# A change to a kernel

A Trainium2 kernel in Tile for eight cores. Each change is traced through the code before it is run; then its result is given, and at the end why.

## The inputs

The reference program's inputs, by name, type and shape, before any split over the cores:

~~~text
x: bfloat16 [4, 512, 512]
ctx_1024: bfloat16 [4, 512, 256]
g_xattn: bfloat16 [1]
g_ffn: bfloat16 [1]
L0_xattn_Wq: bfloat16 [128, 256]
L0_xattn_bq: bfloat16 [128]
L0_xattn_Wk: bfloat16 [128, 256]
L0_xattn_bk: bfloat16 [128]
L0_ffn_Wg_s: bfloat16 [512, 352]
L0_ffn_Wu_s: bfloat16 [512, 352]
L0_ffn_Wd_s: bfloat16 [352, 512]
L0_ffn_Wg: bfloat16 [8, 512, 352]
L0_ffn_Wu: bfloat16 [8, 512, 352]
L0_ffn_Wd: bfloat16 [8, 352, 512]
L0_ffn_Wr: bfloat16 [512, 8]
L0_ffn_br: bfloat16 [8]
L0_ffn_rb: bfloat16 [8]
~~~

## The kernel

This version passes the check below.

~~~python
from concourse import bass, mybir
from concourse.libnrt import PhysicalAddress, get_dma_mask_from_physical, logical_to_physical_core_id
F32 = mybir.dt.float32
BF16 = mybir.dt.bfloat16
F16 = mybir.dt.float16
U32 = mybir.dt.uint32
I32 = mybir.dt.int32
AF = mybir.ActivationFunctionType
ALU = mybir.AluOpType
AX = mybir.AxisListType
EN = mybir.EngineType
E = 8
H = 352
D = 512
HB = (0, 128, 224)
C = 256
PAD = 768
def input_shard_spec():
    return {
        "x": (("core_a", "core_b"), "hbm", None),
        "ctx_1024": (("core_a", "core_b"), None, None),
    }
def rank_in_chip(arm):
    return arm.logical % 8
def root_of(arm):
    phys = logical_to_physical_core_id(arm.logical - arm.logical % 8, arm.node_id_4, trn_type="TRN2")
    return PhysicalAddress.from_phys(phys, node_id=arm.node_id_4), get_dma_mask_from_physical(arm.pa.phys, phys)
def kernel(tc, ins, outs):
    nc = tc.nc
    out = outs[0]
    with (
        tc.sbuf_pool(name="const", bufs=1) as cp,
        tc.sbuf_pool(name="w", bufs=1) as wp,
        tc.sbuf_pool(name="big", bufs=1) as bp,
        tc.sbuf_pool(name="work", bufs=3) as kp,
        tc.psum_pool(name="ps", bufs=1) as pp,
    ):
        ctxs = [bp.tile([128, 2, 256], BF16, name=f"ctxs{i}") for i in range(2)]
        ctx_v = ins["ctx_1024"][0].rearrange("(t p) c -> p t c", p=128)
        nc.sync.dma_start(out=ctxs[0][:], in_=ctx_v[:, 0:2, :])
        nc.scalar.dma_start(out=ctxs[1][:], in_=ctx_v[:, 2:4, :])
        nc.scalar.preload_act_table_set("natural_log_exp_and_others")
        xs = bp.tile([128, 2, 512], BF16, name="xs")
        nc.sync.dma_start(out=xs[:], in_=ins["x"][0].rearrange("(t p) n -> p t n", p=128))
        wqk = [cp.tile([128, 256], BF16, name=f"wqk{i}") for i in range(2)]
        nc.scalar.dma_start(out=wqk[1][:], in_=ins["L0_xattn_Wk"][:, :])
        nc.sync.dma_start(out=wqk[0][:], in_=ins["L0_xattn_Wq"][:, :])
        ident = cp.tile([128, 128], BF16, name="ident")
        nc.gpsimd.memset(ident[:], 0.0)
        nc.gpsimd.affine_select(out=ident[:], in_=ident[:], compare_op=ALU.not_equal, fill=1.0, base=0, pattern=[[-1, 128]], channel_multiplier=1)
        bqk = cp.tile([128, 2], BF16, name="bqk")
        gg = cp.tile([128, 2], BF16, name="gg")
        nc.sync.dma_start(out=bqk[:, 1:2], in_=ins["L0_xattn_bk"][:].rearrange("(p o) -> p o", o=1))
        nc.sync.dma_start(out=bqk[:, 0:1], in_=ins["L0_xattn_bq"][:].rearrange("(p o) -> p o", o=1))
        nc.sync.dma_start(out=gg[:, 0:1], in_=ins["g_xattn"][:].unsqueeze(0).broadcast_to([128, 1]))
        nc.gpsimd.dma_start(out=gg[:, 1:2], in_=ins["g_ffn"][:].unsqueeze(0).broadcast_to([128, 1]))
        wr = cp.tile([128, 4, E], BF16, name="wr")
        nc.gpsimd.dma_start(out=wr[:], in_=ins["L0_ffn_Wr"][:, :].rearrange("(k p) e -> p k e", p=128))
        rbias = cp.tile([1, 2, E], BF16, name="rbias")
        nc.gpsimd.dma_start(out=rbias[:, 0, :], in_=ins["L0_ffn_br"][:].unsqueeze(0))
        nc.gpsimd.dma_start(out=rbias[:, 1, :], in_=ins["L0_ffn_rb"][:].unsqueeze(0))
        junk = cp.tile([128, 512], BF16, name="junk")
        nc.vector.memset(junk[:], 0.0)
        epsc = cp.tile([128, 1], F32, name="epsc")
        nc.vector.memset(epsc[:], 1e-5)
        ones = cp.tile([128, 128], BF16, name="ones")
        nc.vector.memset(ones[:], 1.0)
        iota8 = cp.tile([128, 4, E], F32, name="iota8")
        nc.gpsimd.iota(iota8[:], pattern=[[0, 4], [1, E]], base=0, channel_multiplier=0, allow_small_or_imprecise_dtypes=True)
        iotap = cp.tile([128, 512], F16, name="iotap")
        nc.gpsimd.iota(iotap[:], pattern=[[1, 512]], base=1, channel_multiplier=0, allow_small_or_imprecise_dtypes=True)
        info = cp.tile([1, 24], I32, name="info")
        for i, v in enumerate((1, C, 3, 2)):
            nc.gpsimd.memset(info[0:1, 16 + i:17 + i], v)
        pb = cp.tile([128, 2, 16], F32, name="pb")
        nc.gpsimd.memset(pb[:], 0.0)
        iota1 = cp.tile([128, C], BF16, name="iota1")
        nc.gpsimd.iota(iota1[:], pattern=[[1, C]], base=1, channel_multiplier=0, allow_small_or_imprecise_dtypes=True)
        upper = cp.tile([128, 128], BF16, name="upper")
        nc.gpsimd.affine_select(out=upper[:], in_=ones[:], compare_op=ALU.is_ge, fill=0.0, base=0, pattern=[[1, 128]], channel_multiplier=-1)
        wgs, wus, wds = [], [], []
        for e in range(E + 1):
            if e == 0:
                g_, u_, d_ = (ins[f"L0_ffn_W{c}_s"][:, :] for c in "gud")
            else:
                g_, u_, d_ = (ins[f"L0_ffn_W{c}"][e - 1] for c in "gud")
            wg = wp.tile([128, 4, H], BF16, name=f"wg{e}")
            wu = wp.tile([128, 4, H], BF16, name=f"wu{e}")
            wd = wp.tile([128, 3, D], BF16, name=f"wd{e}")
            nc.sync.dma_start(out=wg[:], in_=g_.rearrange("(k p) h -> p k h", p=128))
            nc.sync.dma_start(out=wu[:], in_=u_.rearrange("(k p) h -> p k h", p=128))
            nc.gpsimd.memset(wd[0:32, 2, :], 0.0)
            nc.sync.dma_start(out=wd[:, 0:2, :], in_=d_[0:256].rearrange("(k p) h -> p k h", p=128))
            nc.sync.dma_start(out=wd[32:128, 2, :], in_=d_[256:352])
            wgs.append(wg)
            wus.append(wu)
            wds.append(wd)
        tg = cp.tile([128, 2], F32, name="tg")
        eg = cp.tile([128, 2], F32, name="eg")
        bqkf = cp.tile([128, 2], F32, name="bqkf")
        x1 = [bp.tile([128, 512], F32, name=f"x1{l}") for l in range(2)]
        xb = [bp.tile([128, 512], BF16, name=f"xb{l}") for l in range(2)]
        xbT = bp.tile([128, 2, 4, 128], BF16, name="xbT")
        with tc.manual_schedule(engines={EN.PE, EN.DVE, EN.Activation}):
            wj = pp.tile([128, 512], F32, name="wj", tag="s1")
            def spin(n, cols=128, w=wj):
                for _ in range(n):
                    nc.tensor.matmul(w[:, 0:cols], lhsT=junk[:, 0:128], rhs=junk[:, 0:cols], start=True, stop=True)
            ctp = [pp.tile([128, 512], BF16, name=f"ctp{c}", tag="UG"[c]) for c in range(2)]
            ctxT = [bp.tile([128, 512], BF16, name=f"ctxT{c}") for c in range(2)]
            st1 = cp.tile([128, 2, 6], F32, name="st1")
            mv1 = cp.tile([128, 2, 2], F32, name="mv1")
            rs1 = cp.tile([128, 2], F32, name="rs1")
            nb1 = cp.tile([128, 1], F32, name="nb1")
            def ctx_flip(t, c):
                nc.tensor.transpose(ctp[c][:, t * 128:(t + 1) * 128], ctxs[t // 2][:, t % 2, c * 128:(c + 1) * 128], ident[:])
            spin(4, 512)
            spin(2)
            ctx_flip(0, 0)
            ctx_flip(1, 0)
            ctx_flip(0, 1)
            ctx_flip(1, 1)
            ctx_flip(2, 0)
            ctx_flip(3, 0)
            nc.vector.tensor_copy(out=ctxT[0][:], in_=ctp[0][:])
            ctx_flip(2, 1)
            ctx_flip(3, 1)
            nc.scalar.copy(out=ctxT[1][:], in_=ctp[1][:])
            nc.vector.bn_stats(out=st1[:, 0, :], in_=xs[:, 0, :])
            spin(5)
            wtp = pp.tile([128, 2, 2, 128], BF16, name="wtp", tag="s0")
            wqkT = cp.tile([128, 2, 2, 128], BF16, name="wqkT")
            for w in (1, 0):
                for c in range(2):
                    nc.tensor.transpose(wtp[:, w, c, :], wqk[w][:, c * 128:(c + 1) * 128], ident[:])
            nc.vector.tensor_copy(out=wqkT[:], in_=wtp[:])
            nc.vector.tensor_copy(out=bqkf[:], in_=bqk[:])
            nc.vector.tensor_scalar(out=tg[:, 0:1], in0=gg[:, 0:1], scalar1=40.0, scalar2=None, op0=ALU.min)
            spin(4)
            nc.vector.bn_stats(out=st1[:, 1, :], in_=xs[:, 1, :])
            for l in range(2):
                nc.vector.bn_aggr(out=mv1[:, l, :], in_=st1[:, l, :])
            nc.scalar.activation(out=rs1[:], in_=mv1[:, :, 1], func=AF.Ln, bias=epsc[:])
            nc.scalar.activation(out=rs1[:], in_=rs1[:], func=AF.Exp, scale=-0.5)
            nc.scalar.activation(out=eg[:, 0:1], in_=tg[:, 0:1], func=AF.Exp, scale=2.0)
            q = [bp.tile([128, 512], BF16, name=f"q{w}") for w in range(2)]
            for w in (1, 0):
                qp = pp.tile([128, 512], F32, name=f"qp{w}", tag=f"s{2 + w}")
                for c in range(2):
                    nc.tensor.matmul(qp[:], lhsT=wqkT[:, w, c, :], rhs=ctxT[c][:], start=(c == 0), stop=(c == 1))
                if w == 0:
                    nc.vector.tensor_scalar(out=q[0][:], in0=qp[:], scalar1=bqkf[:, 0:1], scalar2=None, op0=ALU.add)
                else:
                    nc.scalar.activation(out=q[1][:], in_=qp[:], func=AF.Identity, bias=bqkf[:, 1:2])
            xn = [bp.tile([128, 512], BF16, name=f"xn{l}") for l in range(2)]
            xnT = [bp.tile([128, 4, 128], BF16, name=f"xnT{l}") for l in range(2)]
            nc.vector.tensor_scalar(out=nb1[:], in0=mv1[:, 1, 0:1], scalar1=rs1[:, 1:2], scalar2=-1.0, op0=ALU.mult, op1=ALU.mult)
            spin(4)
            nc.scalar.activation(out=xn[1][:], in_=xs[:, 1, :], func=AF.Identity, scale=rs1[:, 1:2], bias=nb1[:])
            nc.vector.tensor_scalar(out=xn[0][:], in0=xs[:, 0, :], scalar1=mv1[:, 0, 0:1], scalar2=rs1[:, 0:1], op0=ALU.subtract, op1=ALU.mult)
            xm = []
            st2 = cp.tile([128, 2, 4, 6], F32, name="st2")
            def gate(i):
                nc.vector.tensor_scalar(out=eg[:, i:i + 1], in0=eg[:, i:i + 1], scalar1=1.0, scalar2=None, op0=ALU.add)
                nc.vector.reciprocal(out=eg[:, i:i + 1], in_=eg[:, i:i + 1])
                nc.vector.tensor_scalar(out=tg[:, i:i + 1], in0=eg[:, i:i + 1], scalar1=-2.0, scalar2=1.0, op0=ALU.mult, op1=ALU.add)
            eps, nmx, pes, zs, dgs, pts = {}, {}, {}, {}, {}, {}
            def energy(t):
                eps[t] = pp.tile([128, 512], F32, name="ep", tag=("s0", "s1", "U", "s0")[t])
                nc.tensor.matmul(eps[t][:], lhsT=q[0][:, t * 128:(t + 1) * 128], rhs=q[1][:], start=True, stop=True)
            def top(t):
                nmx[t] = kp.tile([128, 1], F32, name="nmx")
                nc.vector.reduce_max(out=nmx[t][:], in_=eps[t][:], axis=AX.X, negate=True)
            def expo(t):
                pes[t] = kp.tile([128, 512], BF16, name="pe")
                zs[t] = kp.tile([128, 1], F32, name="z")
                nc.scalar.activation(out=pes[t][:], in_=eps[t][:], func=AF.Exp, bias=nmx[t][:], accum_out=zs[t][:])
            def diag(t):
                rz = kp.tile([128, 1], F32, name="rz")
                nc.vector.reciprocal(out=rz[:], in_=zs[t][:])
                dgs[t] = kp.tile([128, 128], BF16, name="dg")
                nc.vector.tensor_scalar(out=dgs[t][:], in0=ident[:], scalar1=rz[:], scalar2=tg[:, 0:1], op0=ALU.mult, op1=ALU.mult)
            def flip(t):
                ptp = pp.tile([128, 4, 128], F32, name="ptp", tag="GU"[t % 2])
                for j in range(4):
                    nc.tensor.matmul(ptp[:, j, :], lhsT=pes[t][:, j * 128:(j + 1) * 128], rhs=dgs[t][:], start=True, stop=True)
                pts[t] = kp.tile([128, 4, 128], BF16, name="pt")
                nc.scalar.copy(out=pts[t][:], in_=ptp[:])
            def mix(t):
                cs = slice(t * 128, (t + 1) * 128)
                for l in range(2):
                    nc.tensor.matmul(xm[l][:, cs], lhsT=ident[:], rhs=xs[:, l, cs], start=True, stop=False)
                    for j in range(4):
                        nc.tensor.matmul(xm[l][:, cs], lhsT=xnT[l][:, j, :], rhs=pts[t][:, j, :], start=False, stop=(j == 3))
            def stats(t):
                cs = slice(t * 128, (t + 1) * 128)
                for l in range(2):
                    nc.vector.bn_stats(out=st2[:, l, t, :], in_=xm[l][:, cs])
            gate(0)
            spin(4)
            energy(0)
            energy(1)
            energy(2)
            top(0)
            expo(0)
            top(1)
            expo(1)
            top(2)
            xtp = [pp.tile([128, 4, 128], BF16, name=f"xtp{l}", tag=f"s{3 - l}") for l in range(2)]
            for l in range(2):
                for j in range(4):
                    nc.tensor.transpose(xtp[l][:, j, :], xn[l][:, j * 128:(j + 1) * 128], ident[:])
            diag(0)
            expo(2)
            nc.vector.tensor_copy(out=xnT[0][:], in_=xtp[0][:])
            wh = pp.tile([128, 512], F32, name="wh", tag="G")
            spin(2, 512, wh)
            energy(3)
            flip(0)
            wm = pp.tile([128, 512], F32, name="wm", tag="s1")
            spin(1, 512, wm)
            diag(1)
            nc.vector.tensor_copy(out=xnT[1][:], in_=xtp[1][:])
            flip(1)
            top(3)
            xm += [pp.tile([128, 512], F32, name=f"xm{l}", tag=f"s{3 - l}") for l in range(2)]
            mix(0)
            expo(3)
            diag(2)
            stats(0)
            flip(2)
            mix(1)
            diag(3)
            flip(3)
            stats(1)
            mix(2)
            nc.vector.tensor_scalar(out=tg[:, 1:2], in0=gg[:, 1:2], scalar1=40.0, scalar2=None, op0=ALU.min)
            nc.scalar.activation(out=eg[:, 1:2], in_=tg[:, 1:2], func=AF.Exp, scale=2.0)
            stats(2)
            gate(1)
            wk = pp.tile([128, 512], F32, name="wk", tag="s1")
            spin(1, 512, wk)
            mix(3)
            stats(3)
            spin(6, 512, wk)
            nc.scalar.copy(out=x1[0][:], in_=xm[0][:])
            mv2 = cp.tile([128, 2, 2], F32, name="mv2")
            rs2 = cp.tile([128, 2], F32, name="rs2")
            nb2 = cp.tile([128, 1], F32, name="nb2")
            for l in range(2):
                nc.vector.bn_aggr(out=mv2[:, l, :], in_=st2[:, l, :, :].rearrange("p a b -> p (a b)"))
            nc.scalar.activation(out=rs2[:], in_=mv2[:, :, 1], func=AF.Ln, bias=epsc[:])
            nc.scalar.activation(out=rs2[:], in_=rs2[:], func=AF.Exp, scale=-0.5)
            nc.vector.tensor_scalar(out=nb2[:], in0=mv2[:, 1, 0:1], scalar1=rs2[:, 1:2], scalar2=-1.0, op0=ALU.mult, op1=ALU.mult)
            nc.vector.tensor_scalar(out=xb[0][:], in0=xm[0][:], scalar1=mv2[:, 0, 0:1], scalar2=rs2[:, 0:1], op0=ALU.subtract, op1=ALU.mult)
            nc.scalar.activation(out=xb[1][:], in_=xm[1][:], func=AF.Identity, scale=rs2[:, 1:2], bias=nb2[:])
            x2p = [pp.tile([128, 4, 128], BF16, name=f"x2p{l}", tag=("s0", "U")[l]) for l in range(2)]
            for l in (1, 0):
                for j in range(4):
                    nc.tensor.transpose(x2p[l][:, j, :], xb[l][:, j * 128:(j + 1) * 128], ident[:])
            nc.scalar.copy(out=xbT[:, 1], in_=x2p[1][:])
            nc.vector.tensor_copy(out=xbT[:, 0], in_=x2p[0][:])
            nc.scalar.copy(out=x1[1][:], in_=xm[1][:])
        sg = [bp.tile([128, 3, C], BF16, name=f"sg{i}") for i in range(2)]
        uc = [bp.tile([128, 3, C], BF16, name=f"uc{i}") for i in range(2)]
        yP = [bp.tile([128, 2, PAD], BF16, name=f"yP{c}") for c in range(2)]
        for t_ in sg + uc:
            nc.gpsimd.memset(t_[:], 0.0)
        rt = pp.tile([128, 64], F32, name="rt", tag="s1")
        xgp = [pp.tile([128, 2, C], F32, name=f"xgp{i}", tag=("s0", "s3")[i]) for i in range(2)]
        sel = [bp.tile([128, 2, C], BF16, name=f"sel{e}") for e in range(E)]
        selP = [bp.tile([128, 512], BF16, name=f"selP{l}") for l in range(2)]
        selT = bp.tile([128, 4, 2, 128], BF16, name="selT")
        pr = [nc.tensor.shape_register(e) for e in range(E)]
        ar = [nc.scalar.shape_register(e) for e in range(2 * E)]
        ob = [bp.tile([128, 256], BF16, name=f"ob{i}") for i in range(4)]
        def glu_mm(w_, p_, rhs_of, bs=range(3)):
            for b in bs:
                for k in range(4):
                    o_, r_ = rhs_of(p_[:, b, :], k)
                    nc.tensor.matmul(o_, lhsT=w_[:, k, HB[b]:HB[b] + 128], rhs=r_, start=(k == 0), stop=(k == 3))
        with tc.manual_schedule(engines={EN.PE, EN.DVE, EN.Activation}):
            for l in (1, 0):
                lp = rt[:, l * E:(l + 1) * E]
                nc.tensor.matmul(lp, lhsT=ones[0:1, :], rhs=rbias[:, 0, :], start=True, stop=False)
                nc.tensor.matmul(lp, lhsT=ones[0:1, :], rhs=rbias[:, 1, :], start=False, stop=False)
                for k in range(4):
                    nc.tensor.matmul(lp, lhsT=xbT[:, l, k, :], rhs=wr[:, k, :], start=False, stop=(k == 3))
            mx = cp.tile([128, 2, 8], F32, name="mx")
            ix = cp.tile([128, 2, 8], U32, name="ix")
            for l in range(2):
                nc.vector.max(out=mx[:, l, :], in_=rt[:, l * E:(l + 1) * E])
            for l in range(2):
                nc.vector.max_index(out=ix[:, l, :], in_max=mx[:, l, :], in_values=rt[:, l * E:(l + 1) * E])
            s = cp.tile([128, 2, 2], F32, name="s")
            nc.vector.tensor_scalar(out=s[:], in0=mx[:, :, 0:2], scalar1=-85.0, scalar2=None, op0=ALU.max)
            nc.scalar.activation(out=s[:], in_=s[:], func=AF.Exp, scale=-1.0)
            oh = cp.tile([128, 4, E], F32, name="oh")
            nc.vector.tensor_tensor(out=oh[:].rearrange("p (l k) e -> p l k e", l=2), in0=iota8[:].rearrange("p (l k) e -> p l k e", l=2), in1=ix[:, :, 0:2].unsqueeze(3).broadcast_to([128, 2, 2, E]), op=ALU.is_equal)
            oh4 = oh[:].rearrange("p (l k) e -> p l k e", l=2)
            msk = cp.tile([128, 2, E], BF16, name="msk")
            nc.vector.tensor_tensor(out=msk[:], in0=oh4[:, :, 0, :], in1=oh4[:, :, 1, :], op=ALU.add)
            shr = lambda o, k: (o.rearrange("p (l t) -> p l t", l=2), xbT[:, :, k, :])
            gp_ = pp.tile([128, 3, C], F32, name="gp", tag="G")
            up_ = pp.tile([128, 3, C], F32, name="up", tag="U")
            glu_mm(wgs[0], gp_, shr, (0, 1))
            y0 = pp.tile([128, 2, C], F32, name="y0", tag="s2")
            nc.tensor.matmul(y0[:], lhsT=junk[:, 0:128], rhs=junk[:], start=True, stop=True)
            cum = rt[:, 16:32].rearrange("p (l e) -> p l e", l=2)
            cnt = rt[:, 32:40]
            nc.tensor.matmul(cum[:, 0, :], lhsT=upper[:], rhs=msk[:, 0, :], start=True, stop=True)
            nc.tensor.matmul(cum[:, 1, :], lhsT=upper[:], rhs=msk[:, 1, :], start=True, stop=False)
            nc.tensor.matmul(cum[:, 1, :], lhsT=ones[:], rhs=msk[:, 0, :], start=False, stop=True)
            nc.tensor.matmul(cnt, lhsT=ones[:], rhs=msk[:, 0, :], start=True, stop=False)
            nc.tensor.matmul(cnt, lhsT=ones[:], rhs=msk[:, 1, :], start=False, stop=True)
            glu_mm(wgs[0], gp_, shr, (2,))
            ssg = bp.tile([128, 3, C], BF16, name="ssg")
            nc.scalar.activation(out=ssg[:], in_=gp_[:], func=AF.Silu)
            nc.vector.tensor_scalar(out=s[:], in0=s[:], scalar1=1.0, scalar2=None, op0=ALU.add)
            sm = cp.tile([128, 2, 1], F32, name="sm")
            nc.vector.tensor_tensor(out=sm[:], in0=s[:, :, 0:1], in1=s[:, :, 1:2], op=ALU.add)
            nc.vector.reciprocal(out=sm[:], in_=sm[:])
            pm = cp.tile([128, 2, E], F32, name="pm")
            nc.vector.tensor_tensor(out=pm[:], in0=cum, in1=msk[:], op=ALU.mult)
            nc.vector.tensor_scalar(out=info[0:1, 0:E], in0=cnt[0:1, :], scalar1=1.0, scalar2=float(C), op0=ALU.max, op1=ALU.min)
            def pick(e, en=nc.vector):
                for l in range(2):
                    en.tensor_scalar(out=sel[e][:, l, :], in0=iota1[:], scalar1=pm[:, l, e:e + 1], scalar2=None, op0=ALU.is_equal)
            def gather(e):
                for k in range(4):
                    for l in range(2):
                        nc.tensor.matmul(xgp[k // 2][:, k % 2, :].shape_from_register(pr[e]), lhsT=xb[l][:, k * 128:(k + 1) * 128], rhs=sel[e][:, l, :].shape_from_register(pr[e]), start=(l == 0), stop=(l == 1))
                xg = kp.tile([128, 4, C], BF16, name="xg")
                return xg
            def take(e, xg):
                for i in range(2):
                    nc.scalar.activation(out=xg[:, 2 * i:2 * i + 2, :].shape_from_register(ar[2 * e + 1]), in_=xgp[i][:].shape_from_register(ar[2 * e + 1]), func=AF.Copy)
            pick(0)
            glu_mm(wus[0], up_, shr, (0, 1))
            why = "the loads are clamped when they are written"
            _, pn = nc.values_load_multi_w_load_instructions(info[0:1, 0:E], engines=[EN.PE], min_val=1, max_val=C, skip_runtime_bounds_check_because=why)
            for h in range(2):
                nc.tensor.move_shape(pr[4 * h:4 * h + 4], [[(1, pn[4 * h + i])] for i in range(4)])
            _, an = nc.values_load_multi_w_load_instructions(info[0:1, 0:E], engines=[EN.Activation], min_val=1, max_val=C, skip_runtime_bounds_check_because=why)
            _, ak = nc.values_load_multi_w_load_instructions(info[0:1, 16:20], engines=[EN.Activation], min_val=1, max_val=C, skip_runtime_bounds_check_because=why)
            for h in range(4):
                nc.scalar.move_shape(ar[4 * h:4 * h + 4], [[(ak[0], an[2 * h + i // 2]), (ak[1], ak[2 + i % 2]), (ak[0], ak[0]), (ak[0], ak[0])] for i in range(4)])
            xg = gather(0)
            take(0, xg)
            glu_mm(wus[0], up_, shr, (2,))
            pick(1)
            for e in range(5, E):
                pick(e, nc.gpsimd)
            wv = cp.tile([128, 2, 2], F32, name="wv")
            nc.vector.tensor_tensor(out=wv[:, :, 0:1], in0=s[:, :, 1:2], in1=sm[:], op=ALU.mult)
            nc.vector.tensor_tensor(out=wv[:, :, 1:2], in0=s[:, :, 0:1], in1=sm[:], op=ALU.mult)
            nc.vector.tensor_copy(out=pb[:, 0, 9:16], in_=cnt[:, 0:7])
            nc.vector.tensor_tensor(out=pb[:, 1, 8:16], in0=pb[:, 0, 8:16], in1=pb[:, 0, 7:15], op=ALU.add)
            nc.vector.tensor_tensor(out=pb[:, 0, 8:16], in0=pb[:, 1, 8:16], in1=pb[:, 1, 6:14], op=ALU.add)
            nc.vector.tensor_tensor(out=pb[:, 1, 8:16], in0=pb[:, 0, 8:16], in1=pb[:, 0, 4:12], op=ALU.add)
            nc.vector.tensor_copy(out=info[0:1, 8:16], in_=pb[0:1, 1, 8:16])
            gpos = cp.tile([128, 2, E], F32, name="gpos")
            nc.vector.tensor_tensor(out=gpos[:], in0=cum, in1=pb[:, 1, 8:16].unsqueeze(1).broadcast_to([128, 2, E]), op=ALU.add)
            hs = bp.tile([128, 3, C], BF16, name="hs")
            nc.vector.tensor_tensor(out=hs[:], in0=up_[:], in1=ssg[:], op=ALU.mult)
            for l in range(2):
                nc.vector.tensor_tensor(out=oh4[:, l], in0=oh4[:, l], in1=gpos[:, l, :].unsqueeze(1).broadcast_to([128, 2, E]), op=ALU.mult)
            gk = cp.tile([128, 4], F32, name="gk")
            nc.vector.reduce_sum(out=gk[:], in_=oh[:], axis=AX.X)
            pick(2)
            tmp = [bp.tile([128, 512], BF16, name=f"tmp{l}") for l in range(2)]
            def place(l, en, i):
                if i < 2:
                    en.tensor_scalar(out=(tmp, selP)[i][l][:], in0=iotap[:], scalar1=gk[:, 2 * l + i:2 * l + i + 1], scalar2=wv[:, l, i:i + 1], op0=ALU.is_equal, op1=ALU.mult)
                else:
                    en.tensor_tensor(out=selP[l][:], in0=selP[l][:], in1=tmp[l][:], op=ALU.add)
            for i in range(3):
                place(0, nc.gpsimd, i)
            hq = {}
            def down(e, cb, out_):
                for b in range(3):
                    nc.tensor.matmul(out_.shape_from_register(pr[e]), lhsT=wds[e + 1][:, b, cb * 128:cb * 128 + 128], rhs=hq[e][:, b, :].shape_from_register(pr[e]), start=(b == 0), stop=(b == 2))
            def downs(e, c, y_, en):
                for cb in range(2):
                    down(e, 2 * c + cb, y_[:, cb, :])
                if en is nc.vector:
                    nc.vector.tensor_copy(out=yP[c][:, :, bass.ds(do[e], C)], in_=y_[:])
                else:
                    nc.scalar.copy(out=yP[c][:, :, bass.ds(ao[e], C)], in_=y_[:])
            for e in range(E):
                gp_ = pp.tile([128, 3, C], F32, name="gp", tag="G")
                up_ = pp.tile([128, 3, C], F32, name="up", tag="U")
                ro = lambda o, k, e=e, xg=xg: (o.shape_from_register(pr[e]), xg[:, k, :].shape_from_register(pr[e]))
                glu_mm(wgs[e + 1], gp_, ro)
                nc.scalar.activation(out=sg[e % 2][:].shape_from_register(ar[2 * e]), in_=gp_[:].shape_from_register(ar[2 * e]), func=AF.Silu)
                if e + 1 < E:
                    xg = gather(e + 1)
                    take(e + 1, xg)
                if e == 0:
                    _, ao = nc.values_load_multi_w_load_instructions(info[0:1, 8:16], engines=[EN.Activation], min_val=0, max_val=512, skip_runtime_bounds_check_because=why)
                if e == 4:
                    _, do = nc.values_load_multi_w_load_instructions(info[0:1, 8:16], engines=[EN.DVE], min_val=0, max_val=512, skip_runtime_bounds_check_because=why)
                    y1 = pp.tile([128, 2, C], F32, name="y1", tag="s1")
                    nc.tensor.matmul(y1[:], lhsT=junk[:, 0:128], rhs=junk[:], start=True, stop=True)
                if e > 3:
                    downs(e - 4, 1, y1, nc.vector)
                if e == 7:
                    stp = pp.tile([128, 4, 2, 128], BF16, name="stp", tag="s0")
                    for j in range(4):
                        for l in range(2):
                            nc.tensor.transpose(stp[:, j, l, :], selP[l][:, j * 128:(j + 1) * 128], ident[:])
                    nc.vector.tensor_copy(out=selT[:], in_=stp[:])
                    y2 = pp.tile([128, 2, C], F32, name="y2", tag="s3")
                    nc.tensor.matmul(y2[:], lhsT=junk[:, 0:128], rhs=junk[:], start=True, stop=True)
                glu_mm(wus[e + 1], up_, ro)
                nc.scalar.activation(out=uc[e % 2][:].shape_from_register(ar[2 * e]), in_=up_[:].shape_from_register(ar[2 * e]), func=AF.Copy)
                if e > 0:
                    downs(e - 1, 0, y0, nc.scalar)
                hq[e] = bp.tile([128, 3, C], BF16, name=f"hT{e}")
                nc.vector.tensor_tensor(out=hq[e][:], in0=uc[e % 2][:], in1=sg[e % 2][:], op=ALU.mult)
                if e < 2:
                    pick(3 + e)
                elif e < 5:
                    place(1, nc.vector, e - 2)
            ys = {}
            op = {}
            def shared_down(l, c, tag):
                op[l, c] = pp.tile([128, 256], F32, name=f"op{l}{c}", tag=tag)
                for b in range(3):
                    nc.tensor.matmul(op[l, c][:], lhsT=hs[:, b, l * 128:(l + 1) * 128], rhs=wds[0][:, b, c * 256:c * 256 + 256], start=(b == 0), stop=False)
            def spread(c, tags):
                ys[c] = [bp.tile([128, 2, 256], BF16, name=f"ys{c}_{h}") for h in range(2)]
                for h in range(2):
                    tp = pp.tile([128, 2, 256], BF16, name="tp", tag=tags[h])
                    for i in range(2):
                        for cb in range(2):
                            nc.tensor.transpose(tp[:, i, cb * 128:(cb + 1) * 128], yP[c][:, cb, (2 * h + i) * 128:(2 * h + i + 1) * 128], ident[:])
                    if h == 1 - c:
                        nc.scalar.copy(out=ys[c][h][:], in_=tp[:])
                    else:
                        nc.vector.tensor_copy(out=ys[c][h][:], in_=tp[:])
            def combine(l, c):
                for j in range(4):
                    nc.tensor.matmul(op[l, c][:], lhsT=selT[:, j, l, :], rhs=ys[c][j // 2][:, j % 2, :], start=False, stop=(j == 3))
                nc.vector.scalar_tensor_tensor(out=ob[2 * c + l][:], in0=op[l, c][:], scalar=tg[:, 1:2], in1=x1[l][:, c * 256:c * 256 + 256], op0=ALU.mult, op1=ALU.add)
            shared_down(0, 0, "G")
            downs(4, 1, y1, nc.scalar)
            y3 = pp.tile([128, C], F32, name="y3", tag="s0")
            nc.tensor.matmul(y3[:], lhsT=junk[:, 0:128], rhs=junk[:, 0:C], start=True, stop=True)
            down(7, 0, y0[:, 0, :])
            down(7, 1, y3[:])
            nc.vector.tensor_copy(out=yP[0][:, 0, bass.ds(do[7], C)], in_=y0[:, 0, :])
            nc.scalar.copy(out=yP[0][:, 1, bass.ds(ao[7], C)], in_=y3[:])
            shared_down(1, 0, "U")
            downs(5, 1, y2, nc.scalar)
            spread(0, ("s0", "s2"))
            downs(6, 1, y1, nc.scalar)
            downs(7, 1, y2, nc.scalar)
            combine(0, 0)
            combine(1, 0)
            shared_down(0, 1, "s0")
            shared_down(1, 1, "s2")
            spread(1, ("s1", "s3"))
            combine(0, 1)
            combine(1, 1)
        ov = out[:, :, :].rearrange("b (h t p) n -> p (b h) t n", h=2, t=2)
        ev = [bp.tile([128, 7, 256], BF16, name=f"ev{i}") for i in range(4)]
        dst = [lambda r, i=i: ov[:, r, i % 2, i // 2 * 256:i // 2 * 256 + 256] for i in range(4)]
        with tc.collective(replica_groups=[list(range(8))], shared_outs=[t[:] for t in ev], sems=4) as cc:
            for arm in tc.SwitchCoreId([EN.Pool, EN.SP]):
                me = rank_in_chip(arm)
                root, mask = root_of(arm)
                if me == 0:
                    cc.wait_entry_barrier(synchronizes=[t[:] for t in ev])
                    inc = 0
                    for r in range(1, 8):
                        p_ = logical_to_physical_core_id(arm.logical + r, arm.node_id_4, trn_type="TRN2")
                        inc += bin(get_dma_mask_from_physical(p_, arm.pa.phys)).count("1")
                    for i in range(4):
                        for j in ((0, 1), (), (2,), (3,))[i]:
                            nc.sync.dma_start(out=dst[j](0), in_=ob[j][:])
                        cc.wait_inc(cc.sems[i], inc, acquire=[ev[i][:]])
                        nc.sync.dma_start(out=dst[i](slice(1, 8)), in_=ev[i][:])
                else:
                    for i in range(4):
                        cc.remote_dma(ev[i][:, me - 1], ob[i][:], remote_sem=cc.sems[i], pid=root.pnc, routing_id=root.rid, dma_engine_mask=mask)
~~~

## The check

Each version is built for the chip and then run in the instruction-level simulator with its race detector on. The run must end, and the outputs must be finite and agree with the reference within bounds. A version can fail by a data race, a semaphore race, a deadlock, NaN or inf, wrong values, a read of memory that it has not written, or a refusal by the build. The simulator fills memory that was never written with NaN and refuses most reads of bytes that still belong to an earlier tile. Tile gives a tile its slot at its first write; tiles of one tag take their slots in the order in which the code first writes them, while other ready work may be reordered; a deadlock over slots is found when the kernel is built.

## Change 1, to the kernel above

~~~diff
--- before.py
+++ after.py
@@ -140,30 +140,34 @@
             nc.vector.bn_stats(out=st1[:, 1, :], in_=xs[:, 1, :])
             for l in range(2):
                 nc.vector.bn_aggr(out=mv1[:, l, :], in_=st1[:, l, :])
-            nc.scalar.activation(out=rs1[:], in_=mv1[:, :, 1], func=AF.Ln, bias=epsc[:])
-            nc.scalar.activation(out=rs1[:], in_=rs1[:], func=AF.Exp, scale=-0.5)
-            nc.scalar.activation(out=eg[:, 0:1], in_=tg[:, 0:1], func=AF.Exp, scale=2.0)
             q = [bp.tile([128, 512], BF16, name=f"q{w}") for w in range(2)]
             for w in (1, 0):
                 qp = pp.tile([128, 512], F32, name=f"qp{w}", tag=f"s{2 + w}")
                 for c in range(2):
                     nc.tensor.matmul(qp[:], lhsT=wqkT[:, w, c, :], rhs=ctxT[c][:], start=(c == 0), stop=(c == 1))
                 if w == 0:
-                    nc.vector.tensor_scalar(out=q[0][:], in0=qp[:], scalar1=bqkf[:, 0:1], scalar2=None, op0=ALU.add)
+                    for cs in (slice(0, 128), slice(128, 512)):
+                        nc.vector.tensor_scalar(out=q[0][:, cs], in0=qp[:, cs], scalar1=bqkf[:, 0:1], scalar2=None, op0=ALU.add)
                 else:
                     nc.scalar.activation(out=q[1][:], in_=qp[:], func=AF.Identity, bias=bqkf[:, 1:2])
+            nc.scalar.activation(out=rs1[:], in_=mv1[:, :, 1], func=AF.Ln, bias=epsc[:])
+            nc.scalar.activation(out=rs1[:], in_=rs1[:], func=AF.Exp, scale=-0.5)
+            nc.scalar.activation(out=eg[:, 0:1], in_=tg[:, 0:1], func=AF.Exp, scale=2.0)
             xn = [bp.tile([128, 512], BF16, name=f"xn{l}") for l in range(2)]
             xnT = [bp.tile([128, 4, 128], BF16, name=f"xnT{l}") for l in range(2)]
             nc.vector.tensor_scalar(out=nb1[:], in0=mv1[:, 1, 0:1], scalar1=rs1[:, 1:2], scalar2=-1.0, op0=ALU.mult, op1=ALU.mult)
             spin(4)
             nc.scalar.activation(out=xn[1][:], in_=xs[:, 1, :], func=AF.Identity, scale=rs1[:, 1:2], bias=nb1[:])
-            nc.vector.tensor_scalar(out=xn[0][:], in0=xs[:, 0, :], scalar1=mv1[:, 0, 0:1], scalar2=rs1[:, 0:1], op0=ALU.subtract, op1=ALU.mult)
             xm = []
             st2 = cp.tile([128, 2, 4, 6], F32, name="st2")
-            def gate(i):
-                nc.vector.tensor_scalar(out=eg[:, i:i + 1], in0=eg[:, i:i + 1], scalar1=1.0, scalar2=None, op0=ALU.add)
-                nc.vector.reciprocal(out=eg[:, i:i + 1], in_=eg[:, i:i + 1])
-                nc.vector.tensor_scalar(out=tg[:, i:i + 1], in0=eg[:, i:i + 1], scalar1=-2.0, scalar2=1.0, op0=ALU.mult, op1=ALU.add)
+            def gate(i, step):
+                g_, t_ = eg[:, i:i + 1], tg[:, i:i + 1]
+                if step == 0:
+                    nc.vector.tensor_scalar(out=g_, in0=g_, scalar1=1.0, scalar2=None, op0=ALU.add)
+                elif step == 1:
+                    nc.vector.reciprocal(out=g_, in_=g_)
+                else:
+                    nc.vector.tensor_scalar(out=t_, in0=g_, scalar1=-2.0, scalar2=1.0, op0=ALU.mult, op1=ALU.add)
             eps, nmx, pes, zs, dgs, pts = {}, {}, {}, {}, {}, {}
             def energy(t):
                 eps[t] = pp.tile([128, 512], F32, name="ep", tag=("s0", "s1", "U", "s0")[t])
@@ -196,15 +200,17 @@
                 cs = slice(t * 128, (t + 1) * 128)
                 for l in range(2):
                     nc.vector.bn_stats(out=st2[:, l, t, :], in_=xm[l][:, cs])
-            gate(0)
-            spin(4)
             energy(0)
             energy(1)
             energy(2)
             top(0)
             expo(0)
+            gate(0, 0)
+            nc.vector.tensor_scalar(out=xn[0][:], in0=xs[:, 0, :], scalar1=mv1[:, 0, 0:1], scalar2=rs1[:, 0:1], op0=ALU.subtract, op1=ALU.mult)
+            gate(0, 1)
             top(1)
             expo(1)
+            gate(0, 2)
             top(2)
             xtp = [pp.tile([128, 4, 128], BF16, name=f"xtp{l}", tag=f"s{3 - l}") for l in range(2)]
             for l in range(2):
@@ -234,10 +240,7 @@
             flip(3)
             stats(1)
             mix(2)
-            nc.vector.tensor_scalar(out=tg[:, 1:2], in0=gg[:, 1:2], scalar1=40.0, scalar2=None, op0=ALU.min)
-            nc.scalar.activation(out=eg[:, 1:2], in_=tg[:, 1:2], func=AF.Exp, scale=2.0)
             stats(2)
-            gate(1)
             wk = pp.tile([128, 512], F32, name="wk", tag="s1")
             spin(1, 512, wk)
             mix(3)
@@ -247,6 +250,7 @@
             mv2 = cp.tile([128, 2, 2], F32, name="mv2")
             rs2 = cp.tile([128, 2], F32, name="rs2")
             nb2 = cp.tile([128, 1], F32, name="nb2")
+            nc.vector.tensor_scalar(out=tg[:, 1:2], in0=gg[:, 1:2], scalar1=40.0, scalar2=None, op0=ALU.min)
             for l in range(2):
                 nc.vector.bn_aggr(out=mv2[:, l, :], in_=st2[:, l, :, :].rearrange("p a b -> p (a b)"))
             nc.scalar.activation(out=rs2[:], in_=mv2[:, :, 1], func=AF.Ln, bias=epsc[:])
@@ -295,6 +299,7 @@
             s = cp.tile([128, 2, 2], F32, name="s")
             nc.vector.tensor_scalar(out=s[:], in0=mx[:, :, 0:2], scalar1=-85.0, scalar2=None, op0=ALU.max)
             nc.scalar.activation(out=s[:], in_=s[:], func=AF.Exp, scale=-1.0)
+            nc.scalar.activation(out=eg[:, 1:2], in_=tg[:, 1:2], func=AF.Exp, scale=2.0)
             oh = cp.tile([128, 4, E], F32, name="oh")
             nc.vector.tensor_tensor(out=oh[:].rearrange("p (l k) e -> p l k e", l=2), in0=iota8[:].rearrange("p (l k) e -> p l k e", l=2), in1=ix[:, :, 0:2].unsqueeze(3).broadcast_to([128, 2, 2, E]), op=ALU.is_equal)
             oh4 = oh[:].rearrange("p (l k) e -> p l k e", l=2)
@@ -362,12 +367,16 @@
             gpos = cp.tile([128, 2, E], F32, name="gpos")
             nc.vector.tensor_tensor(out=gpos[:], in0=cum, in1=pb[:, 1, 8:16].unsqueeze(1).broadcast_to([128, 2, E]), op=ALU.add)
             hs = bp.tile([128, 3, C], BF16, name="hs")
-            nc.vector.tensor_tensor(out=hs[:], in0=up_[:], in1=ssg[:], op=ALU.mult)
+            suc = bp.tile([128, 3, C], BF16, name="suc")
+            nc.scalar.copy(out=suc[:], in_=up_[:])
+            nc.vector.tensor_tensor(out=hs[:], in0=suc[:], in1=ssg[:], op=ALU.mult)
             for l in range(2):
                 nc.vector.tensor_tensor(out=oh4[:, l], in0=oh4[:, l], in1=gpos[:, l, :].unsqueeze(1).broadcast_to([128, 2, E]), op=ALU.mult)
             gk = cp.tile([128, 4], F32, name="gk")
             nc.vector.reduce_sum(out=gk[:], in_=oh[:], axis=AX.X)
             pick(2)
+            for i in range(3):
+                gate(1, i)
             tmp = [bp.tile([128, 512], BF16, name=f"tmp{l}") for l in range(2)]
             def place(l, en, i):
                 if i < 2:
@@ -409,7 +418,6 @@
                     for j in range(4):
                         for l in range(2):
                             nc.tensor.transpose(stp[:, j, l, :], selP[l][:, j * 128:(j + 1) * 128], ident[:])
-                    nc.vector.tensor_copy(out=selT[:], in_=stp[:])
                     y2 = pp.tile([128, 2, C], F32, name="y2", tag="s3")
                     nc.tensor.matmul(y2[:], lhsT=junk[:, 0:128], rhs=junk[:], start=True, stop=True)
                 glu_mm(wus[e + 1], up_, ro)
@@ -418,6 +426,8 @@
                     downs(e - 1, 0, y0, nc.scalar)
                 hq[e] = bp.tile([128, 3, C], BF16, name=f"hT{e}")
                 nc.vector.tensor_tensor(out=hq[e][:], in0=uc[e % 2][:], in1=sg[e % 2][:], op=ALU.mult)
+                if e == 7:
+                    nc.vector.tensor_copy(out=selT[:], in_=stp[:])
                 if e < 2:
                     pick(3 + e)
                 elif e < 5:
@@ -445,14 +455,14 @@
                 nc.vector.scalar_tensor_tensor(out=ob[2 * c + l][:], in0=op[l, c][:], scalar=tg[:, 1:2], in1=x1[l][:, c * 256:c * 256 + 256], op0=ALU.mult, op1=ALU.add)
             shared_down(0, 0, "G")
             downs(4, 1, y1, nc.scalar)
-            y3 = pp.tile([128, C], F32, name="y3", tag="s0")
+            y3 = pp.tile([128, C], F32, name="y3", tag="U")
             nc.tensor.matmul(y3[:], lhsT=junk[:, 0:128], rhs=junk[:, 0:C], start=True, stop=True)
             down(7, 0, y0[:, 0, :])
             down(7, 1, y3[:])
             nc.vector.tensor_copy(out=yP[0][:, 0, bass.ds(do[7], C)], in_=y0[:, 0, :])
             nc.scalar.copy(out=yP[0][:, 1, bass.ds(ao[7], C)], in_=y3[:])
+            downs(5, 1, y2, nc.scalar)
             shared_down(1, 0, "U")
-            downs(5, 1, y2, nc.scalar)
             spread(0, ("s0", "s2"))
             downs(6, 1, y1, nc.scalar)
             downs(7, 1, y2, nc.scalar)
~~~

### Trace

1. Hunks in order.
 - The `rs1`/`eg[:, 0:1]` activations move on ACT from before the q loop to after it.
 - `q[0]` is evacuated in columns 0:128 and 128:512 of `qp0` (tag s2).
 - `xn[0]` moves behind `expo(0)`, and `gate` is split into steps 0, 1, 2 on `eg`/`tg`.
 - `spin(4)` and `gate(0)` before `energy(0)` go; the three gate steps are threaded between the tops.
 - The min on `tg[:, 1:2]` moves before the second `bn_aggr`, the Exp into `eg[:, 1:2]` after the Exp of `s`, and `gate(1, i)` after `pick(2)`.
 - New tile `suc` [128, 3, 256] BF16: ACT copies `up_` (tag U) into it, and `hs` reads it.
 - The `selT` copy of `stp` (tag s0) moves behind `hq[7]` on DVE.
 - `y3` changes tag from s0 to U, and `downs(5, 1, y2, ...)` moves before `shared_down(1, 0, "U")`.

2. First ACT move. PE, DVE and ACT keep written order here, so a cycle between queues is the danger. The ACT order is now `ctxT[1]` copy, `q[1]`, Ln, Exp, Exp of `eg`, `xn[1]`. `q[1]` needs `qp1` from PE, which needs `wqkT`, `ctxT` and, on `q[1]`'s side, `bqkf`; all are made earlier. Ln needs `mv1`, written by the `bn_aggr` calls that precede the `q[0]` pieces on DVE. DVE next issues `nb1`, which waits for `rs1`; nothing ACT does before `rs1` waits on `nb1`. No ring forms.

3. Split of `q[0]`. The pieces cover 0:128 and 128:512, all 512 columns. `energy(0)` reads `q[0][:, 0:128]`, and `energy(1)` and `energy(2)` read 128:384; each is after its writer. During these DVE reads of s2, does PE write s2? PE's `spin(4)` writes `wj` in s1, and the energies write s0, s1 and U. The next s2 writer is `xtp[1]`, which must take the slot after `qp0`'s last read. That bank is safe.

4. DVE order afterwards: `nb1`, `top(0)`, gate 0 step 0, `xn[0]`, step 1, `top(1)`, step 2, `top(2)`, `diag(0)`. Could `top(0)` wait for something behind it? It needs `energy(0)`, hence `q[0]`, `q[1]` and a free s0. The previous s0 tile `wtp` was read by the `wqkT` copy, long before. `ep` 1 takes s1 after `wj`, which has only writes left; `ep` 2 takes U after `ctp[1]`, read by the ACT copy into `ctxT[1]`. None needs `xn[0]`.
 The `xtp[0]` transposes do need `xn[0]`, but they follow the three energies on PE. ACT `expo(0)` needs `nmx[0]` from `top(0)`; `expo(1)` needs `top(1)`, behind step 1, which needs only `eg` from an earlier ACT Exp.

5. Gate 0 values. `eg[:, 0:1]` gets +1, the reciprocal, then `tg[:, 0:1]` = 1 − 2/(e^{2g}+1). The first reader of the gated value is `diag(0)`, `scalar2=tg[:, 0:1]`, after step 2. The steps stay in sequence 0, 1, 2. For the same-engine dependences between them Tile emits waits from tracked accesses; the Vector page of the Trainium skill warns about a same-engine read-after-write without one. No call with the old one-argument signature remains: `gate(0)` and `gate(1)` are both removed.

6. Gate 1. `tg[:, 1:2]` receives min(g, 40) on DVE, in the first block. ACT reads it in the Exp after `s`, giving at most e^80, about 5.5e34, finite in fp32. Then `for i in range(3): gate(1, i)` on DVE. Does any reader see ungated `tg[:, 1:2]`? The only one is `scalar=tg[:, 1:2]` in `combine`, at the end. `diag` uses column 0 only. The overwrite of column 1 by step 2 follows ACT's read through `eg`. Right value, right time.

7. `suc`. ACT issues it after `take(0, xg)`. Its input needs `glu_mm(wus[0], up_, shr, (2,))`, which on PE follows `gather(0)`. `gather(0)` needs `pick(0)`, earlier on DVE, and the `info` loads on PE, whose counts DVE writes earlier. `take(0)` waits on `gather(0)` only. So ACT reaches the copy without DVE work behind `hs`. `hs` then reads two SBUF BF16 tiles, legal on VectorE and both from partition 0. The PSUM read spans 3072 bytes, two banks of U, as one ACT input, the same span as the Silu of `gp_`. U's next tile, `up` for e = 0, waits for the copy, issued ahead of that expert's ACT work. The extra rounding to BF16 is what `uc` already does for the routed experts.
 SBUF: 1536 bytes more per partition; weights are 9 × 8704 = 78336, `big` about 84 KB, the work pool about 14 KB, const under 10 KB, so the sum is far below 208 KiB.

8. `selT`. `stp` is 4·2·128·2 = 2048 bytes, one bank. It is written at e = 7 and now read after `hq[7]`. `hq[7]` waits for `uc[1]` from ACT, which waits for `glu_mm(wus[8], ...)`. Does PE before that need `selT` or s0? Between them PE does `y2` (s3), the up matmuls (U) and `downs(6, 0, y0)` (s2). The first use of `selT` is `combine(0, 0)`. The next s0 tile is `tp` in `spread(0)`, after everything, so DVE can always reach the copy.

9. `y3` in U. Sequence of that tag: `up` e = 7, `y3`, `op10`. `up` is released by ACT's `uc` copy. `y3` is first written by the `junk` matmul over all 256 columns, so the register-shaped `down(7, 1, y3[:])` leaves finite zeros beyond its count. `y3` is read by `nc.scalar.copy(out=yP[0][:, 1, ...])`. `op10` then waits for that copy. ACT ahead of it: `downs(6, 0)`'s copy and `downs(4, 1)`'s copy, both fed by earlier PE work. No wait on `shared_down(1, 0)` exists, and PE now has `downs(5, 1)` in between. `op[0, 0]` holds G, a separate slot. At 1 KiB `y3` fits U's two banks.

10. Moved `downs(5, 1)`. Overlapping expert windows in `yP[1]` require increasing e. The writes run 0 to 3 on DVE, then 4, 5, 6, 7 on ACT: kept. `y2` carries 5 then 7, `y1` carries 4 then 6; ACT's evacuations come in PE's order. For `yP[0]`, expert 7 remains last, before `spread(0)`. `y0` (s2) is read by DVE before `tp` takes s2. Order holds.

11. Weighing. No removed block carried a wait needed elsewhere; the removed `spin(4)` only wrote `wj`. The riskiest new access is `y3` sharing tag U between `up` and `op10`; it is closed by the ACT copy of `y3` being issued before anything that depends on `shared_down(1, 0, "U")`. Second is the late `selT` copy, closed because its first reader is `combine`. The forecast is that the version passes.

Verdict before the run: it passes the check (chance of passing: 92 in 100).

### Result

The version passed the check.

## Why change 1 passed

A near version deadlocked:

~~~text
concourse.bass_interp.DeadlockException: Deadlock detected!
Tile ep_313 (needed by I-314, InstMatmult from kernel.py::174) is waiting for a slot of tag 's1' of pool 'ps' (bufs=1); all of that tag's slots are held by wj_239.
If the tiles on a line above must be live at the same time, raise bufs= for their tag or give some of them another tag.
Core 0, ins I-316, InstMatmult from kernel.py::174 deadlocked waiting for instruction I-314, InstMatmult from kernel.py::174 to start in instruction I-316
Core 0, ins I-317, InstMatmult from kernel.py::108 deadlocked waiting for instruction I-316, InstMatmult from kernel.py::174 to start in instruction I-317
[cut]
~~~

From that version to this one:

~~~diff
--- before.py
+++ after.py
@@ -204,5 +204,4 @@
             energy(1)
             energy(2)
-            spin(2)
             top(0)
             expo(0)
~~~

The pool `ps` has `bufs=1`, and `energy(1)` gives `ep` the tag s1, which `wj` holds. Every `spin` without a third argument writes `wj`. The pass therefore depends on the last such call, the `spin(4)` before `xn[1]`, standing ahead of `energy(1)` on PE. Later calls pass `wh`, `wm` or `wk`, so `wj` can be released before `energy(1)` first writes its `ep`.

The near version had `spin(2)` after `energy(2)`. That call still writes `wj`, so the release of `wj` lies behind `energy(1)` in PE's fixed order under `tc.manual_schedule`, while `energy(1)` needs that release for its slot. The message says this: `ep_313`, needed by I-314, waits for tag s1, "held by wj_239". I-316, from the same source line as I-314, waits for I-314 and is likely `energy(2)`. I-317, from another source line, waits for I-316 and is likely the first matmul of that `spin(2)`.

The rule is that a slot is freed only after its tile's last access. It comes from the slot message and the code's order.

On a chip. No chip run of this version is shown, and a pass in the simulator leaves that open.

The trace in hindsight. The forecast was right. Step 4 came nearest, but its reason for s1 is false: "which has only writes left". No `wj` access is left at `energy(1)`; a write left there is the near version's deadlock.

Step 4 is also false in "takes U after `ctp[1]`, read by the ACT copy into `ctxT[1]`": `tag="UG"[c]` puts `ctp[0]` in U, and the DVE copy into `ctxT[0]` reads it; `ctp[1]` is in G.

Step 11 chose `y3` in U as the riskiest access; its closing reason stands, but it passed over s1. The pass settles the doubts on `y3`, the late `selT` copy and the moved `downs(5, 1, y2, nc.scalar)` for the build and the simulator.

To carry over. When warm-up matmuls are moved or removed around a new tile under a fixed engine order, check that every write to the old tile of a one-slot tag is issued before the next tile of that tag is first written. A helper's default argument can hide such a write.
